# A change to a kernel

A Trainium2 kernel in raw Bass. Each change is traced through the code before it is run; then its result is given, and at the end why.

## The inputs

From the reference program:

~~~python
kernel_name = 'mk_adj_resnorm_d2_adj_r2_2f5a1f'
_drawn_inputs = setup_inputs
def setup_inputs(seed: int=0):
    np.random.seed(seed)
    _w = jnp.asarray
    def _rec_inputs():
        import jax
        import jax.numpy as jnp
        _gk = jax.random.key(seed)
        x = -9.806e-05 + 1 * jax.random.normal(jax.random.fold_in(_gk, 1), (4096, 64), jnp.float32)
        _a = jax.random.bernoulli(jax.random.fold_in(_gk, 2), 0.000488281, (4096, 4096))
        _a = jnp.logical_or(_a, jnp.swapaxes(_a, -1, -2))
        _a = jnp.logical_or(_a, jnp.eye(4096, dtype=bool))
        adj = _a.astype(jnp.int32)
        return (x, adj)
    x, adj = _rec_inputs()
    def _L0_gnn_setup():
        import jax, jax.numpy as jnp
        import numpy as np
        N = 4096
        D = 64
        NEG_INF = -9000000000000000.0
        LEAKY_SLOPE = 0.01
        key = jax.random.key(seed)
        k1, k2, k3 = jax.random.split(key, 3)
        h = jax.random.normal(k1, (N, D), dtype=jnp.float32)
        adj = jax.random.randint(k2, (N, N), 0, 2, dtype=jnp.int32)
        bound = float(np.sqrt(6.0 / (2 * D + 1)))
        a = jax.random.uniform(k3, (2 * D, 1), dtype=jnp.float32, minval=-bound, maxval=bound)
        return {'h': h, 'adj': adj, 'a': a}
    _L0_gnn_all = _L0_gnn_setup()
    _L0_gnn_in = {k: v for k, v in _L0_gnn_all.items() if k in ('a',)}
    del _L0_gnn_all
    def _L1_gnn_setup():
        import jax, jax.numpy as jnp
        import numpy as np
        ALPHA = 0.2
        NEG_INF = -9000000000000000.0
        key = jax.random.key(seed)
        k1, k2, k3, k4 = jax.random.split(key, 4)
        N, F_IN, F_OUT = (512, 64, 64)
        h = jax.random.normal(k1, (N, F_IN), dtype=jnp.float32)
        adj = jax.random.randint(k2, (N, N), 0, 2, dtype=jnp.int32)
        lim_W = 1.414 * np.sqrt(6.0 / (F_IN + F_OUT))
        W = jax.random.uniform(k3, (F_IN, F_OUT), minval=-lim_W, maxval=lim_W, dtype=jnp.float32)
        lim_a = 1.414 * np.sqrt(6.0 / (2 * F_OUT + 1))
        a = jax.random.uniform(k4, (2 * F_OUT, 1), minval=-lim_a, maxval=lim_a, dtype=jnp.float32)
        return {'h': h, 'adj': adj, 'W': W, 'a': a}
    _L1_gnn_all = _L1_gnn_setup()
    _L1_gnn_in = {k: v for k, v in _L1_gnn_all.items() if k in ('W', 'a')}
    del _L1_gnn_all
    return {'x': x, 'adj': adj, 'L0_gnn_a': _L0_gnn_in['a'], 'L1_gnn_W': _L1_gnn_in['W'], 'L1_gnn_a': _L1_gnn_in['a']}
def setup_inputs(seed=0):
    import zlib
    import numpy as np
    out = dict(_drawn_inputs(seed))
    spreads = {}
    factors = {}
    for name, (base, spread) in spreads.items():
        noise = np.random.default_rng([zlib.crc32(name.encode()), seed]).standard_normal(out[name].shape)
        drawn = base * np.exp(spread * noise) if base else spread * noise
        out[name] = jnp.asarray(drawn.astype(out[name].dtype))
    for name, factor in factors.items():
        out[name] = (out[name] * factor).astype(out[name].dtype)
    return out
~~~

## The kernel

This version passes the check below. Parts that the changes do not touch are left out, as marked.

~~~python
from contextlib import ExitStack
import concourse.bass as bass
from concourse import mybir
P = 128
N = 4096
F = 64
NQ = 8
TI = 4
KB = 8
NB = 4
ROWS = TI * P
KP = 2
NU = KB // KP
UW = KP * P
FD = F + 1
PD = F + 2
SPLIT = 3
WC = SPLIT * FD
SR = 4
MR = 2
SLOPE = (0.01, 0.2)
EPS = 1e-5
# ... lines 23 to 37 stand in the diff
ALU = mybir.AluOpType
ACT = mybir.ActivationFunctionType
# ... lines 40 to 42 left out
FP8 = mybir.dt.float8e4
E5M2 = mybir.dt.float8e5
I32 = mybir.dt.int32
U32 = mybir.dt.uint32
# ... lines 47 to 49 left out
def fast_attention(nc, x, adj, a0, w1, a1, x1_dram, out, flag, stored):
    with ExitStack() as ctx:
        def sb(name, shape, dt):
            return ctx.enter_context(nc.sbuf_tensor(name, shape, dt))
        def ps(name, shape, dt):
            return ctx.enter_context(nc.psum_tensor(name, shape, dt))
        def sem(name):
            return ctx.enter_context(nc.semaphore(name))
        mask_t = sb("mask_t", [P, NQ, NU, TI * P], U32)
        enc = sb("enc", [P, NU, TI, UW], F32)
        packs = sb("packs", [P, 2, TI, P], U32)
# ... lines 61 to 65 left out
        val = sb("val", [P, KB * NB, FD], F32)
        split = sb("split", [P, 2, NB, 2, 2, FD], F32)
# ... lines 68 to 74 left out
        ident = sb("ident", [P, P], F32)
# ... lines 76 to 84 left out
        bcol = sb("bcol", [P, 2, KB * NB], F32)
# ... lines 86 to 102 left out
        tb = ps("tb", [P, TI, P], F32)
        pg = ps("pg", [P, 512], F32)
        srcb = ps("srcb", [P, 2, 512], F32)
        x_landed = [sem(f"x_landed{i}") for i in range(XP)]
# ... lines 107 to 113 stand in the diff
        ident_zero = sem("ident_zero")
        ident_set = sem("ident_set")
# ... lines 116 to 123 left out
        d_mult = sem("d_mult")
        s_set = sem("s_set")
# ... lines 126 to 132 stand in the diff
        rows_turned = sem("rows_turned")
        xt_set = sem("xt_set")
# ... lines 135 to 147 left out
        w_prod = [sem(f"w_prod{i}") for i in range(2)]
        w_vec = sem("w_vec")
        w_act = sem("w_act")
        w_pool = sem("w_pool")
# ... lines 152 to 160 left out
        poss = sem("poss")
# ... lines 162 to 179 left out
        adj_v = adj.rearrange("(q p t) (u j) -> q u p t j", t=TI, p=P, u=NU)
        x_v = x.rearrange("(h q p t) d -> h p q (t d)", h=XP, t=TI, p=P)
# ... lines 182 to 196 stand in the diff
        pos32 = pos[:, :, :, :].rearrange("p r i b -> p r (i b)").bitcast(U32)
        neg8 = neg[:, :, :, :].bitcast(E5M2)
        pos8 = pos[:, :, :, :].bitcast(E5M2)
        part = scr[:, 0, :].rearrange("p (t s c) -> p t s c", t=TI, s=2)
        num = scr[:, 1, 0:TI * FD].rearrange("p (t c) -> p t c", t=TI)
        tmp = scr[:, 1, TI * FD:2 * TI * FD].rearrange("p (t c) -> p t c", t=TI)
# ... lines 203 to 207 left out
        def later(count):
            return not isinstance(count, int) or count > 0
# ... lines 210 to 212 left out
        def is_first(q):
            return isinstance(q, int) and q == 0
        def is_second(q):
            return isinstance(q, int) and q == 1
        def is_last_but_one(q):
            return isinstance(q, int) and q == NQ - 2
        def is_last(q):
            return isinstance(q, int) and q == NQ - 1
        def all_supertiles(eng, body):
            for layer in range(2):
                body(layer, 0)
                body(layer, 1)
                with eng.Fori(0, (NQ - 4) // 2) as i:
                    body(layer, 2 * i + 2)
# ... lines 227 to 260 stand in the diff
            if layer == 1 and is_first(q):
                eng.wait_ge(pdone[0], EPI[0] * NQ)
            elif later(q):
# ... lines 264 to 271 left out
            ops.tensor_tensor(num, num, tmp, ALU.add).then_inc(done, 1)
        def epilogue_empty_rows(eng, ops, layer, q, Q):
# ... lines 274 to 277 left out
            ops.tensor_scalar(zero_row, num[:, :, F], LEAST, None, ALU.is_lt).then_inc(done, 1)
            eng.wait_ge(done, base + 4)
            ops.tensor_tensor(den, num[:, :, F], zero_row, ALU.add).then_inc(done, 1)
            eng.wait_ge(mean_set, layer + 1)
            ops.tensor_tensor(tmpf, wide(zero_row, F), meanv[:, :].unsqueeze(1)
                                    .broadcast_to([P, TI, F]), ALU.mult).then_inc(done, 1)
            eng.wait_ge(done, base + 6)
            ops.tensor_tensor(numf, numf, tmpf, ALU.add).then_inc(done, 1)
        def epilogue_divide(eng, ops, layer, q, Q):
# ... lines 287 to 290 left out
            ops.tensor_tensor(numf, numf, wide(rden, F), ALU.mult).then_inc(done, 1)
            eng.wait_ge(done, base + 8)
            if layer == 1:
                apart(eng, q)
                ops.tensor_scalar(tmpf, numf, 0.0, None, ALU.min).then_inc(done, 1)
                eng.wait_ge(done, base + 9)
                apart(eng, q)
                ops.tensor_scalar(numf, numf, 0.0, None, ALU.max).then_inc(done, 1)
                eng.wait_ge(elu_exp, q + 1)
                apart(eng, q)
                ops.tensor_scalar(tmpf, tmpf, -1.0, None, ALU.add).then_inc(done, 1)
                eng.wait_ge(done, base + 11)
                ops.tensor_tensor(numf, numf, tmpf, ALU.add).then_inc(done, 1)
                eng.wait_ge(done, base + 12)
            if layer == 0:
                ops.tensor_tensor(numf, numf, val[:, TI * q:TI * q + TI, 0:F], ALU.add).then_inc(done, 1)
            else:
                eng.wait_ge(res_landed, 16 * (q + 1))
                ops.tensor_tensor(numf, numf, resid[:, :, :], ALU.add).then_inc(done, 1)
        def epilogue_norm(eng, ops, layer, q, Q):
# ... lines 311 to 318 left out
            ops.tensor_tensor(numf, numf, wide(mv[:, :, 0], F), ALU.subtract).then_inc(done, 1)
        def epilogue_end(eng, ops, layer, q, Q):
# ... lines 321 to 329 left out
            ops.tensor_tensor(xout[:, :, :], numf, wide(rstd, F), ALU.mult).then_inc(done, 1)
        block = ctx.enter_context(nc.Block())
# ... lines 332 to 357 left out
        def _(pool):
            nc.gpsimd.memset(ident[:, :], 0.0).then_inc(ident_zero, 1)
# ... lines 360 to 364 left out
            nc.gpsimd.affine_select(out=ident[:, :], in_=ident[:, :], compare_op=ALU.not_equal, fill=1.0,
                                    base=0, pattern=[[-1, P]], channel_multiplier=1).then_inc(ident_set, 1)
            nc.gpsimd.memset(val[:, :, F:FD], 1.0).then_inc(ones_col, 1)
# ... lines 368 to 382 stand in the diff
            for i in range(2):
                nc.gpsimd.tensor_copy(proj[i * F:(i + 1) * F, i, 0:F], wl1[i * F:(i + 1) * F, :]).then_inc(proj_low, 1)
# ... lines 385 to 387 left out
            nc.gpsimd.tensor_tensor(s_prod[:, TI:half], x_chunks[:, TI:half],
                                    att0[:, 0, :].unsqueeze(1).broadcast_to([P, half - TI, F]), ALU.mult)\
# ... lines 390 to 404 stand in the diff
                if layer == 0 and is_last(q):
                    groups = {3: (2,), 5: (3, 4, 5)}
                for k in range(KB):
                    for u in loads.get(k, ()):
                        load_adj(q + 1, u)
# ... lines 410 to 415 left out
            def change_layers():
                add_values(NQ - 2)
                pool.wait_ge(pdone[0], EPI[0] * NQ - 4)
                multiply(pool, nc.gpsimd, 1, 6)
                pool.wait_ge(pdone[0], EPI[0] * NQ - 3)
# ... lines 421 to 427 stand in the diff
                v = val[:, NB * g:NB * g + NB, 0:F]
                if g == 0:
# ... lines 430 to 435 left out
            for layer in range(2):
                for q in range(NQ):
                    if layer == 1 and is_first(q):
                        change_layers()
                    else:
# ... lines 441 to 447 stand in the diff
            nc.gpsimd.tensor_tensor(rstd, var, mhalf, ALU.pow).then_inc(rstd_end, 1)
        @block.scalar
        def _(act):
            for h in range(XP):
                act.dma_start(x_chunks[:, h * piece:(h + 1) * piece].rearrange("p (k b) d -> p k (b d)", b=NB), x_v[h])\
# ... lines 453 to 455 left out
            nc.scalar.copy(val[:, 0:half, 0:F], x_chunks[:, 0:half]).then_inc(val_set, 1)
            act.wait_ge(x_landed[2], 16)
            act.wait_ge(x_landed[3], 16)
            nc.scalar.copy(val[:, half:, 0:F], x_chunks[:, half:]).then_inc(val_set, 1)
            act.wait_ge(wt_turned, 1)
            nc.scalar.copy(wt[:, :], tb[0:F, 0, :]).then_inc(wt_copied, 1)
            def exps_of_d(layer, c0, c1, n):
                act.wait_ge(dcen_set, n + 1)
# ... lines 464 to 484 stand in the diff
                    act.wait_ge(projected, g)
                apart(act, g)
                nc.scalar.copy(xt[:, :, :], pg[:, 0:TI * F].rearrange("p (h i) -> p h i", i=P)).then_inc(xt_set, 1)
            def group_values(g):
# ... lines 489 to 493 left out
                nc.scalar.copy(vv[:, g, :, 0:F], v[:, :, 0:F]).then_inc(grp_set, 1)
                nc.scalar.copy(dd[:, g, :], v[:, :, F]).then_inc(grp_set, 1)
                nc.scalar.copy(scol[:, 1, g, :], v[:, :, F + 1]).then_inc(grp_set, 1)
# ... lines 497 to 499 left out
            def compare(layer, q, k):
                Q = NQ * layer + q
# ... lines 502 to 516 stand in the diff
            def body(layer, q):
                done = before(layer, q)
                for k in range(KB):
                    if layer == 1 and is_first(q) and k == KB - 1:
# ... lines 521 to 534 stand in the diff
                    if layer == 0 and is_second(q) and k == 0:
                        keep_parts(0, KB - 1)
                    if layer == 0 and is_second(q) and k == KB - 1:
                        exps_of_s(0, 2, NQ)
# ... lines 539 to 551 stand in the diff
                        if k == 0:
# ... lines 553 to 558 stand in the diff
                        exps_of_s(1, 0, NQ)
                    if layer == 0 and done is not None and k == 0 and not is_second(q):
# ... lines 561 to 575 left out
        @block.vector
        def _(dve):
            def look(n):
                dve.wait_ge(masked, n + 2)
# ... lines 580 to 608 stand in the diff
                                        WORD, None, ALU.bitwise_and).then_inc(masked, 1)
            def extract_first_lower():
# ... lines 611 to 617 stand in the diff
            def find_max(layer, chunks):
# ... lines 619 to 629 left out
            def clip_s(layer, q0, q1):
                flat, cs = scol[:, layer, q0:q1, :].rearrange("p q t -> p (q t)"), slice(TI * q0, TI * q1)
# ... lines 632 to 641 left out
            def set_scur(Q, layer, q):
# ... lines 643 to 654 stand in the diff
                nc.vector.tensor_tensor(w[:, :, :, 2, :], rest, top[:, :, :, 1, :], ALU.subtract)\
# ... lines 656 to 673 stand in the diff
                if layer == 1 and is_first(q):
                    dve.wait_ge(pdone[0], EPI[0] * (NQ - 1) + 2)
                elif later(q):
# ... lines 677 to 701 left out
            def judge():
                dve.wait_ge(looked, NU * NQ + 1)
# ... lines 704 to 727 left out
            def sum_d(h):
                dve.wait_ge(d_mult, h + 1)
                cs = slice(h * piece, (h + 1) * piece)
                nc.vector.tensor_reduce(dcol[:, 0, cs], d_prod[:, cs], AX.X, ALU.add).then_inc(d_set, 1)
            dve.wait_ge(x_landed[0], 16)
            times(0, piece, 1, d_prod).then_inc(d_mult, 1)
# ... lines 734 to 739 left out
            for h in range(1, XP):
                dve.wait_ge(x_landed[h], 16)
                times(h * piece, (h + 1) * piece, 1, d_prod).then_inc(d_mult, 1)
                sum_d(h)
            dve.wait_ge(d_set, XP)
# ... lines 745 to 747 left out
            for i in range(2):
                nc.vector.tensor_copy(proj[i * F:(i + 1) * F, i, F:PD], tb[i * F:(i + 1) * F, 1, 0:2])\
                    .then_inc(proj_set, 1)
# ... lines 751 to 757 stand in the diff
                done = before(1, 0)
                for k in range(KB):
                    if k == 7:
                        multiply(dve, nc.vector, 1, 7)
                        weigh(1, 7)
# ... lines 763 to 786 left out
            def body(layer, q):
# ... lines 788 to 792 left out
                for k in range(KB):
# ... lines 794 to 799 left out
                    positive(layer, q, k)
# ... lines 801 to 813 stand in the diff
                        if k % KP == 0:
                            pack(*next_pair(q, k // KP))
                        else:
                            extract(*next_pair(q, k // KP))
                    if done is not None and k == 0:
                        sum_parts(*done, range(TI // 2, TI))
                    if layer == 0 and is_first(q) and KP <= k < KB - 1:
                        weigh(0, k + 1)
                    if done is not None and done[0] == 0:
                        if k == 2:
# ... lines 824 to 835 stand in the diff
                            set_flag()
                    if layer == 1 and is_second(q) and k == 1:
                        take_mean(1)
                    if layer == 1 and is_second(q) and k == 3:
# ... lines 840 to 845 left out
                    if layer == 0 and is_second(q):
# ... lines 847 to 853 left out
                        if k == 4:
                            times(half, NQ * TI, 0, s_prod).then_inc(s_first, 1)
# ... lines 856 to 864 left out
                    if layer == 0 and is_last(q):
                        if k == 1:
                            dve.wait_ge(grp_set, 3 * (EARLY + 1))
# ... lines 868 to 870 left out
                    if layer == 0 and is_last_but_one(q):
                        if k == 0:
                            dve.wait_ge(grp_set, 3 * EARLY)
# ... lines 874 to 881 left out
            def finish():
# ... lines 883 to 895 left out
                def add_sides(t):
                    dve.wait_ge(side_scaled, t + 1)
                    nc.vector.scalar_tensor_tensor(num[:, t, :], part[:, t, 1, :], acol[:, 1, 1, q, t:t + 1],
                                                   num[:, t, :], ALU.mult, ALU.add).then_inc(tile_added, 1)
# ... lines 900 to 915 left out
                nc.vector.tensor_tensor(numf, numf, wide(rden, F), ALU.mult).then_inc(rows_end, 1)
# ... lines 917 to 924 left out
                for t in range(TI):
                    ins = nc.vector.bn_stats(bst[:, t, :], num[:, t, 0:F])
                ins.then_inc(rows_end, 1)
                dve.wait_ge(rows_end, 6)
                for t in range(TI):
                    ins = nc.vector.bn_aggr(mv[:, t, :], bst[:, t, :])
                ins.then_inc(rows_end, 1)
# ... lines 932 to 937 left out
                nc.vector.tensor_tensor(xout[:, :, :], numf, wide(rstd, F), ALU.mult).then_inc(out_end, 1)
            all_supertiles(dve, body)
# ... lines 940 to 954 stand in the diff
                    pe.wait_ge(signs, KB * (Q - 1))
                elif Q == 1:
                    pe.wait_ge(cmax_set, 1)
                for t in range(TI):
                    ins = nc.tensor.transpose(srcb[:, bank, t * P:(t + 1) * P], scur[:, t:t + 1].broadcast_to([P, P]),
                                              ident[:, :])
                ins.then_inc(spread, 1)
            def turn_stat(layer):
                pe.wait_ge(stat_set, layer + 1)
                nc.tensor.transpose(stat_bank(layer)[0:1, 0:P], stat[:, 0:1], ident[:, :]).then_inc(stat_turned, 1)
# ... lines 965 to 968 left out
            def turn_group(g):
# ... lines 970 to 977 left out
                for h in range(TI // 2):
                    ins = nc.tensor.transpose(pg[:, h * P:(h + 1) * P],
                                              xout[:, 2 * h:2 * h + 2, :].rearrange("p t d -> p (t d)"), ident[:, :])
                ins.then_inc(rows_turned, 1)
            def project_group(g):
                pe.wait_ge(xt_set, g + 1)
                for h in range(TI // 2):
                    ins = nc.tensor.matmul(pg[:, 2 * h * PD:2 * (h + 1) * PD], xt[:, h, :],
                                           proj[:, :, :].rearrange("p t c -> p (t c)"), start=True, stop=True)
                ins.then_inc(projected, 1)
            def products(layer, q, k, between):
                Q = NQ * layer + q
                u = KB * Q + k
                pe.wait_ge(poss, u + 1)
                apart(pe, q)
                if is_first(q):
                    pe.wait_ge(w_vec, WEIGH * (NQ * layer + k + 1))
                    if layer == 1 and k == KB - 1:
                        pe.wait_ge(w_pool, 1)
                    else:
                        pe.wait_ge(w_act, NQ * layer + k + 1)
                for t in range(TI):
                    if t == TI // 2:
                        between()
                    if k == 0 and later(Q):
# ... lines 1003 to 1009 stand in the diff
                            ins = nc.tensor.matmul(
                                acc[t][:, side * WC:(side + 1) * WC], m[:, t * P:(t + 1) * P, b],
                                wmov[:, layer, c, side * WC:(side + 1) * WC], start=first, stop=last, skip_group_check=True)
                    if k == KB - 1 and t < TI - 1:
                        ins.then_inc(acc_ready, 1)
# ... lines 1015 to 1021 stand in the diff
                            acc[t][:, side * WC:(side + 1) * WC], m[:, t * P:(t + 1) * P, b],
                            wmov[:, 1, c, side * WC:(side + 1) * WC], start=False, stop=last, skip_group_check=True)
                return ins
            def last_two_steps():
                u = KB * (2 * NQ - 1) + KB - 2
                pe.wait_ge(poss, u + 1)
                for t in range(TI // 2):
                    one_tile(t, KB - 2)
                pe.wait_ge(poss, u + 2)
# ... lines 1031 to 1036 left out
            def mean_pass(h):
                pe.wait_ge(x_landed[h], 16)
                ins = nc.tensor.matmul(pg[:, :], share[:, :].broadcast_to([P, P]), x_chunks[:, h * piece:(h + 1) * piece],
                                       start=h == 0, stop=h == XP - 1)
                if h == XP - 1:
                    ins.then_inc(mean_ps, 1)
# ... lines 1043 to 1046 left out
            nc.tensor.transpose(tb[0:F, 0, :], wl1[:, :], ident[:, :]).then_inc(wt_turned, 1)
            spread_rows(0, 0)
            pe.wait_ge(wt_copied, 1)
            nc.tensor.matmul(tb[:, 1, 0:2], wt[:, :], att1[:, :], start=True, stop=True).then_inc(wa_ready, 1)
            turn_stat(0)
# ... lines 1052 to 1058 stand in the diff
                done = before(layer, q)
                for k in range(KB):
# ... lines 1061 to 1067 stand in the diff
                            turn_pair(*next_pair(q, k // KP))
                        if layer == 0 and is_first(q) and k in MEAN_STEPS:
                            mean_pass(XP - len(MEAN_STEPS) + MEAN_STEPS.index(k))
                        if layer == 1 and is_second(q) and k == 0:
# ... lines 1072 to 1083 left out
                    if layer == 0 and is_last_but_one(q) and k == 1:
                        pe.wait_ge(grp_set, 3 * EARLY)
# ... lines 1086 to 1088 left out
                    if layer == 1 and is_last(q) and k == 6:
                        pe.wait_ge(ok_set, 2)
                        nc.tensor.transpose(pg[0:1, P:2 * P], ok[:, 0:1], ident[:, :]).then_inc(ok_turned, 1)
# ... lines 1092 to 1102 left out
def general_attention(nc, x, adj, a0, w1, a1, out):
# ... lines 1104 to 1107 left out
    with ExitStack() as ctx:
        def sb(name, shape, dt):
            return ctx.enter_context(nc.sbuf_tensor(name, shape, dt))
        def sem(name):
            return ctx.enter_context(nc.semaphore(name))
# ... lines 1113 to 1116 left out
        ident = sb("g_ident", [P, P], F32)
# ... lines 1118 to 1138 left out
        spread_ps = ctx.enter_context(nc.psum_tensor("g_spread_ps", [P, TI, P], F32))
        turn_ps = ctx.enter_context(nc.psum_tensor("g_turn_ps", [P, 2, TI, P], F32))
        sum_ps = ctx.enter_context(nc.psum_tensor("g_sum_ps", [P, F], F32))
# ... lines 1142 to 1155 left out
        adj_landed = sem("g_adj_landed")
# ... lines 1157 to 1173 left out
        block = ctx.enter_context(nc.Block())
# ... lines 1175 to 1217 left out
        def _(pe):
            pe.wait_ge(constants, 2)
            pe.wait_ge(landed, 16 * 4)
            for layer in range(2):
# ... lines 1222 to 1231 left out
                for g in range(G):
                    if layer or g:
                        pe.wait_ge(d_row_set, G * layer + g)
                    for t in range(TI):
                        c = TI * g + t
                        ins = nc.tensor.matmul(spread_ps[:, t, :], d_col[:, c:c + 1].broadcast_to([P, P]), ident[:, :],
                                               start=True, stop=True)
                    ins.then_inc(d_spread, 1)
                with pe.Fori(0, R) as r:
# ... lines 1241 to 1243 left out
                    def turn(g):
# ... lines 1245 to 1247 left out
                        for t in range(TI):
                            c = TI * g + t
                            ins = nc.tensor.transpose(turn_ps[:, g % 2, t, :], e[:, c * P:(c + 1) * P], ident[:, :])
                        ins.then_inc(w_turned, 1)
                    turn(0)
                    for g in range(G):
# ... lines 1254 to 1257 left out
                        for t in range(TI):
                            c = TI * g + t
                            ins = nc.tensor.matmul(sum_ps[:, :], pt[:, g % 2, t, :], values(layer)[:, c, :],
# ... lines 1261 to 1385 left out
~~~

## The check

Each version is built for the chip and then run in the instruction-level simulator with its race detector on. The run must end, and the outputs must be finite and agree with the reference within bounds. A version can fail by a data race, a semaphore race, a deadlock, NaN or inf, wrong values, a read of memory that it has not written, or a refusal by the build. The simulator fills memory that was never written with NaN and refuses most reads of bytes that still belong to an earlier tile.

## Change 1, to the kernel above

~~~diff
--- before.py
+++ after.py
@@ -23,15 +23,16 @@
 BELOW, ABOVE = -40.0, 20.0
 LEAST = 1e-30
 WORD = 0xFFFFFFFF
-NOT_BINARY = 0xD8D8D8D8
-UPPER, LOWER, LOWERED = 0xE0E0E0E0, 0x1C1C1C1C, 3
+NOT_BINARY = 0xC3C3C3C3
+NARROW = 0xC4C4C4C4
 BIT = (0x20202020, 0x04040404)
 WEAKER = 2.0 ** 7
 EPI = (13, 17)
 EARLY = 5
-LOOKS = (4, 5, 6)
-LATE_LOOKS = (2, 4, 5, 6)
-LATE = 12
+LATE_LOOKS = (0, 2, 3, 4, 5, 6)
+MIDDLE_LOOKS, LAST_LOOKS = (5, 6), 6 * 5
+LOADS = {1: 0, 2: 1, 6: 2, 7: 3}
+ORDER = ((0, 2, 1, 3, 4, 6, 5, 7), (0, 1, 2, 3, 4, 5, 6, 7))
 WEIGH = 2
 XP = 4
 MEAN_STEPS = (2, 4)
@@ -107,7 +108,7 @@
         val_set = sem("val_set")
         a_landed = sem("a_landed")
         w_landed = sem("w_landed")
-        adj_first = sem("adj_first")
+        adj_first = [sem(f"adj_first{i}") for i in range(KP)]
         adj_landed = [sem(f"adj_landed{i}") for i in range(NU)]
         res_landed = sem("res_landed")
         ones_set = sem("ones_set")
@@ -126,7 +127,6 @@
         proj_low = sem("proj_low")
         d_set = sem("d_set")
         looked = sem("looked")
-        lowered = sem("lowered")
         packed = sem("packed")
         turned = sem("turned")
         masked = sem("masked")
@@ -182,15 +182,16 @@
         x1_v = x1_dram.rearrange("(q p t) d -> q p (t d)", t=TI, p=P)
         out_v = out.rearrange("(q p t) d -> q p (t d)", t=TI, p=P)
         half, piece = NQ * TI // 2, NQ * TI // XP
-        def parts_of(layer, g):
-            return split[:, g % 2]
-        def weights_of(layer, g):
+        def parts_of(i):
+            return split[:, i % 2]
+        def weights_of(layer, i):
+            g = block_at(layer, i)
             return wmov[:, layer, NB * g:NB * g + NB]
-        def top_of(layer, g):
-            return parts_of(layer, g).rearrange("p b s r c -> p (b s r c)").bitcast(BF16)\
+        def top_of(i):
+            return parts_of(i).rearrange("p b s r c -> p (b s r c)").bitcast(BF16)\
                 .rearrange("p (b s r c h) -> p b s r c h", b=NB, s=2, r=2, h=2)[:, :, :, :, :, 1]
         lone_mean = enc[:, 0, 0, :].rearrange("p (t d) -> p t d", d=F)
-        enc8 = enc[:, :, :, :].bitcast(FP8)
+        enc8 = [enc[:, u, :, :].bitcast(E5M2 if u % 2 else FP8) for u in range(NU)]
         encw = enc[:, :, :, :].bitcast(U32)
         mask_pairs = mask_t[:, :, :, :].rearrange("p q u i -> p (q u) i")
         neg32 = neg[:, :, :, :].rearrange("p r i b -> p r (i b)").bitcast(U32)
@@ -227,34 +228,44 @@
                     body(layer, 2 * i + 3)
                 body(layer, NQ - 2)
                 body(layer, NQ - 1)
-        def pieces(q, u):
-            return NU * q + u + 2
-        def next_pair(q, u):
-            return (q, u + 1) if u < NU - 1 else (q + 1, 0)
+        def pieces(q, m):
+            return NU * q + m + 2
+        def next_pair(q, m):
+            return (q, m + 1) if m < NU - 1 else (q + 1, 0)
+        def block_at(layer, k):
+            return ORDER[layer][k]
+        def mask_at(block):
+            u, half = block // KP, block % KP
+            return KP * (u // 2) + half, u % 2
+        def landed_of(m):
+            return KP * (m // KP), m % KP
+        def is_weak(g):
+            return mask_at(g)[1] == 1
         def b_lots(layer, g):
             if layer == 0:
-                return 2 if g == 0 else 3
-            return 6 if g < EARLY else {EARLY: 9, EARLY + 1: 11, EARLY + 2: 14}[g]
+                return 3 if is_weak(g) else 2
+            return 6 if g < EARLY else {EARLY: 8, EARLY + 1: 11, EARLY + 2: 14}[g]
         def s_lots(layer, q):
             return 6 if layer else 2 if q < 2 else 4
         def before(layer, q):
             if is_first(q):
                 return None if layer == 0 else (0, NQ - 1, NQ - 1)
             return layer, q - 1, NQ * layer + q - 1
-        def multiply(eng, ops, layer, g):
-            n = NQ * layer + g
+        def multiply(eng, ops, layer, i):
+            n = NQ * layer + i
+            g = block_at(layer, i)
             cs = slice(NB * g, NB * g + NB)
             if layer == 1:
                 eng.wait_ge(grp_set, 3 * (g + 1))
-            elif g:
-                eng.wait_ge(poss, max(g - 1, 1))
+            elif i:
+                eng.wait_ge(poss, max(i - 1, 1))
             eng.wait_ge(b_set, b_lots(layer, g))
             if n > 1:
                 eng.wait_ge(w_vec, WEIGH * (n - 1))
                 eng.wait_ge(w_act, n - 1)
-            ops.tensor_tensor(parts_of(layer, g)[:, :, :, 0, :], val[:, cs, :].unsqueeze(2).broadcast_to([P, NB, 2, FD]),
+            ops.tensor_tensor(parts_of(i)[:, :, :, 0, :], val[:, cs, :].unsqueeze(2).broadcast_to([P, NB, 2, FD]),
                               bcol[:, :, cs].rearrange("p s b -> p b s").unsqueeze(3).broadcast_to([P, NB, 2, FD]),
-                              ALU.mult).then_inc(w_prod[g % 2], 1)
+                              ALU.mult).then_inc(w_prod[i % 2], 1)
         def epilogue_sums(eng, ops, layer, q, Q):
             done, base = pdone[layer], EPI[layer] * q
             numf, tmpf = num[:, :, 0:F], tmp[:, :, 0:F]
@@ -368,15 +379,19 @@
             nc.gpsimd.memset(proj[:, :, :], 0.0).then_inc(proj_zero, 1)
             pool.wait_ge(ones_set, 3)
             def load_adj(q, u):
+                if is_second(q):
+                    pool.wait_ge(turned, KP)
                 if later(q):
-                    pool.wait_ge(packed, pieces(q - 1, u))
-                nc.gpsimd.dma_start(enc8[:, u, :, :], adj_v[q, u]).then_inc(adj_landed[u], 16)
+                    pool.wait_ge(packed, NU * (q - 1) + KP * (u // 2) + 1)
+                nc.gpsimd.dma_start(enc8[u], adj_v[q, u]).then_inc(adj_landed[u], 16)
             pool.wait_ge(x_landed[0], 16)
             cut = P * NB
-            nc.gpsimd.dma_start(enc8[:, 0, :, 0:cut], adj_v[0, 0][:, :, 0:cut]).then_inc(adj_first, 16)
-            nc.gpsimd.dma_start(enc8[:, 0, :, cut:], adj_v[0, 0][:, :, cut:]).then_inc(adj_landed[0], 16)
+            for u in range(KP):
+                nc.gpsimd.dma_start(enc8[u][:, :, 0:cut], adj_v[0, u][:, :, 0:cut]).then_inc(adj_first[u], 16)
             pool.wait_ge(x_landed[2], 16)
-            for u in range(1, NU):
+            for u in range(KP):
+                nc.gpsimd.dma_start(enc8[u][:, :, cut:], adj_v[0, u][:, :, cut:]).then_inc(adj_landed[u], 16)
+            for u in range(KP, NU):
                 load_adj(0, u)
             pool.wait_ge(w_landed, 16 * 4)
             pool.wait_ge(proj_zero, 1)
@@ -390,15 +405,15 @@
                 .then_inc(s_next, 1)
             pool.wait_ge(val_set, 2)
             pool.wait_ge(ones_col, 1)
-            for g in range(KB):
-                multiply(pool, nc.gpsimd, 0, g)
-                if g % KP == 1:
-                    load_adj(1, g // KP)
+            for i in range(KB):
+                multiply(pool, nc.gpsimd, 0, i)
+                if i in LOADS:
+                    load_adj(1, LOADS[i])
             def body(layer, q):
                 done = before(layer, q)
                 stages = {0: epilogue_sums, 1: epilogue_empty_rows, 2: epilogue_divide, 4: epilogue_norm,
                           5: epilogue_end}
-                loads = {0: (0,), 2: (1,), 4: (2,), 6: (3,)} if layer == 0 and not (is_first(q) or is_last(q)) else {}
+                loads = {0: (0,), 1: (1,), 4: (2,), 5: (3,)} if layer == 0 and not (is_first(q) or is_last(q)) else {}
                 groups = {}
                 if layer == 0 and is_last_but_one(q):
                     groups = {3: (0,), 5: (1,)}
@@ -421,7 +436,7 @@
                 nc.gpsimd.tensor_tensor(rstd, var, mhalf, ALU.pow).then_inc(pdone[0], 1)
                 w = weights_of(1, 7).rearrange("p b (s c) -> p b s c", s=2)[:, :, :, 0:2 * FD]
                 pool.wait_ge(w_vec, WEIGH * (NQ + 7) + 1)
-                nc.gpsimd.tensor_copy(w, top_of(1, 7).rearrange("p b s r c -> p b s (r c)")).then_inc(w_pool, 1)
+                nc.gpsimd.tensor_copy(w, top_of(7).rearrange("p b s r c -> p b s (r c)")).then_inc(w_pool, 1)
                 add_values(NQ - 1)
             def add_values(g):
                 pool.wait_ge(grp_set, 3 * g + 1)
@@ -441,7 +456,7 @@
                         body(layer, q)
             pool.wait_ge(mean_set, 2)
             pool.wait_ge(lone_set, 1)
-            pool.wait_ge(packed, pieces(NQ - 1, NU - 1))
+            pool.wait_ge(packed, NU * NQ - 1)
             nc.gpsimd.tensor_tensor(lone_mean, wide(lone[:, :], F), meanv[:, :].unsqueeze(1).broadcast_to([P, TI, F]),
                                     ALU.mult).then_inc(lone_mean_set, 1)
             pool.wait_ge(var_end, 1)
@@ -464,21 +479,22 @@
                 nc.scalar.activation(bcol[:, 0, c0:c1], dcen[:, c0:c1], ACT.Exp).then_inc(b_set, 1)
                 nc.scalar.activation(bcol[:, 1, c0:c1], dcen[:, c0:c1], ACT.Exp, scale=SLOPE[layer])\
                     .then_inc(b_set, 1)
-            def even_out(c0, c1, sets):
-                g0, g1 = c0 // NB, c1 // NB
-                weak = bcol[:, :, :].rearrange("p s (g b) -> p s g b", b=NB)[:, :, g0 + 1 - g0 % 2:g1:2, :]
+            def even_out(weak, sets):
                 act.wait_ge(b_set, sets)
                 nc.scalar.activation(weak, weak, ACT.Copy, scale=WEAKER).then_inc(b_set, 1)
+            both_weak = bcol[:, :, :].rearrange("p s (h r) -> p s h r", h=2)[:, :, :, KP * NB:2 * KP * NB]
+            def weak_groups(g0, g1):
+                return bcol[:, :, NB * g0:NB * g1]
             def exps_of_s(layer, q0, q1):
                 act.wait_ge(scen_set, s_lots(layer, q0))
                 for side, scale in ((0, 1 - SLOPE[layer]), (1, SLOPE[layer] - 1)):
                     nc.scalar.activation(acol[:, layer, side, q0:q1, :].rearrange("p q t -> p (q t)"),
                                          scen[:, side, TI * q0:TI * q1], ACT.Exp, scale=scale).then_inc(a_set, 1)
-            def keep_parts(layer, g):
-                n = NQ * layer + g
-                w = weights_of(layer, g).rearrange("p b (s c) -> p b s c", s=2)[:, :, :, 0:2 * FD]
+            def keep_parts(layer, i):
+                n = NQ * layer + i
+                w = weights_of(layer, i).rearrange("p b (s c) -> p b s c", s=2)[:, :, :, 0:2 * FD]
                 act.wait_ge(w_vec, WEIGH * n + 1)
-                nc.scalar.copy(w, top_of(layer, g).rearrange("p b s r c -> p b s (r c)")).then_inc(w_act, 1)
+                nc.scalar.copy(w, top_of(i).rearrange("p b s r c -> p b s (r c)")).then_inc(w_act, 1)
             def copy_turned(g):
                 act.wait_ge(rows_turned, g + 1)
                 if later(g):
@@ -502,15 +518,14 @@
                 u = KB * Q + k
                 if k == 0:
                     act.wait_ge(spread, Q + 1)
-                    if layer == 0 and is_first(q):
-                        act.wait_ge(d_set, 1)
-                if layer == 0 and is_first(q) and k % KP == 0:
-                    act.wait_ge(d_set, k // KP + 1)
+                g = block_at(layer, k)
+                if layer == 0 and is_first(q):
+                    act.wait_ge(d_set, g // KP + 1)
                 if later(u - SR + 1):
                     act.wait_ge(mm_done, u - SR + 1)
                 apart(act, q)
                 for b in range(NB):
-                    c = NB * k + b
+                    c = NB * g + b
                     ins = nc.scalar.activation(neg[:, k % SR, :, b], srcb[:, q % 2, :], ACT.Sign,
                                                bias=dcol[:, layer, c:c + 1])
                 ins.then_inc(signs, 1)
@@ -521,14 +536,14 @@
                         copy_turned(NQ - 1)
                         group_values(NQ - 1)
                         exps_of_d(1, NB * (NQ - 1), NB * NQ, 4)
-                        even_out(NB * (NQ - 1), NB * NQ, 13)
+                        even_out(weak_groups(NQ - 1, NQ), 13)
                     compare(layer, q, k)
                     if layer == 0 and is_first(q):
                         if k == 0:
                             exps_of_d(0, 0, KB * NB, 0)
                         else:
                             if k == 1:
-                                even_out(0, KB * NB, 2)
+                                even_out(both_weak, 2)
                             keep_parts(0, k - 1)
                         if k == 6:
                             exps_of_s(0, 0, 2)
@@ -539,13 +554,12 @@
                     if layer == 0 and is_last_but_one(q):
                         if k == 3:
                             exps_of_d(1, 0, NB * EARLY, 1)
-                            even_out(0, NB * EARLY, 5)
+                            even_out(weak_groups(KP, 2 * KP), 5)
                         if k == 6:
                             keep_parts(1, 0)
                     if layer == 0 and is_last(q):
                         if k == 4:
                             exps_of_d(1, NB * EARLY, NB * (EARLY + 1), 2)
-                            even_out(NB * EARLY, NB * (EARLY + 1), 8)
                         if k == 6:
                             keep_parts(1, 2)
                     if layer == 1 and is_first(q):
@@ -553,6 +567,7 @@
                             group_values(NQ - 2)
                         if k == 2:
                             exps_of_d(1, NB * (NQ - 2), NB * (NQ - 1), 3)
+                            even_out(weak_groups(NQ - 2, NQ - 1), 10)
                         if k in (0, 1, 6):
                             keep_parts(1, {0: 4, 1: 5, 6: 6}[k])
                     if layer == 1 and is_second(q) and k == 1:
@@ -580,29 +595,21 @@
                 dve.wait_ge(looked, n + 1)
                 nc.vector.scalar_tensor_tensor(odd[:, :], mask_pairs[:, n, :], NOT_BINARY, odd[:, :],
                                                ALU.bitwise_and, ALU.bitwise_or).then_inc(looked, 1)
-            def lower(q, u, piece, made):
-                dve.wait_ge(adj_landed[u], 16 * (q + 1))
-                if later(piece - 1):
-                    dve.wait_ge(turned, piece - 1)
+            def pack(q, m):
+                u, half = landed_of(m)
+                for v in (u, u + 1):
+                    dve.wait_ge(adj_landed[v], 16 * (q + 1))
+                if later(NU * q + m - 1):
+                    dve.wait_ge(turned, NU * q + m)
                 apart(dve, q)
-                nc.vector.tensor_scalar(packs[:, (u + 1) % 2, :, :], encw[:, u, :, P:UW], LOWERED, LOWER,
-                                        ALU.logical_shift_right, ALU.bitwise_and)\
-                    .then_inc(made, 1)
-            def pack(q, u):
-                lower(q, u, pieces(q, u) - 1, lowered)
-                dve.wait_ge(lowered, NU * q + u)
-                nc.vector.scalar_tensor_tensor(packs[:, (u + 1) % 2, :, :], encw[:, u, :, 0:P], UPPER,
-                                               packs[:, (u + 1) % 2, :, :], ALU.bitwise_and, ALU.bitwise_or)\
+                nc.vector.scalar_tensor_tensor(packs[:, m % 2, :, :], encw[:, u + 1, :, half * P:(half + 1) * P], NARROW,
+                                               encw[:, u, :, half * P:(half + 1) * P], ALU.bitwise_and, ALU.bitwise_or)\
                     .then_inc(packed, 1)
-            def extract(q, u):
-                dve.wait_ge(turned, pieces(q, u))
+            def extract(q, m):
+                dve.wait_ge(turned, pieces(q, m))
                 apart(dve, q)
-                nc.vector.tensor_scalar(mask_t[:, q, u, :], tb[:, :, :].rearrange("p t i -> p (t i)").bitcast(U32),
+                nc.vector.tensor_scalar(mask_t[:, q, m, :], tb[:, :, :].rearrange("p t i -> p (t i)").bitcast(U32),
                                         WORD, None, ALU.bitwise_and).then_inc(masked, 1)
-            def pack_first_upper():
-                dve.wait_ge(adj_first, 16)
-                nc.vector.tensor_scalar(packs[:, 0, :, :], encw[:, 0, :, 0:P], UPPER, None, ALU.bitwise_and)\
-                    .then_inc(packed, 1)
             def extract_first_upper():
                 dve.wait_ge(turned, 1)
                 nc.vector.tensor_scalar(mask_t[:, 0, 0, :], tb[:, :, :].rearrange("p t i -> p (t i)").bitcast(U32),
@@ -611,7 +618,7 @@
                 dve.wait_ge(turned, 2)
                 dve.wait_ge(masked, 1)
                 nc.vector.scalar_tensor_tensor(mask_t[:, 0, 0, :],
-                                               tb[:, :, :].rearrange("p t i -> p (t i)").bitcast(U32), WORD,
+                                               tb[:, :, :].rearrange("p t i -> p (t i)").bitcast(U32), NARROW,
                                                mask_t[:, 0, 0, :], ALU.bitwise_and, ALU.bitwise_or).then_inc(masked, 1)
             def over_rows(a, tiles):
                 return a.unsqueeze(1).broadcast_to([P, tiles, F])
@@ -643,12 +650,12 @@
                 if later(Q):
                     dve.wait_ge(spread, Q)
                 nc.vector.tensor_copy(scur[:, :], scol[:, layer, q, :]).then_inc(scur_set, 1)
-            def weigh(layer, g):
-                n = NQ * layer + g
-                both, top = parts_of(layer, g), top_of(layer, g)
+            def weigh(layer, i):
+                n = NQ * layer + i
+                both, top = parts_of(i), top_of(i)
                 rest = both[:, :, :, 1, :]
-                w = weights_of(layer, g).rearrange("p b (s r c) -> p b s r c", s=2, r=SPLIT)
-                dve.wait_ge(w_prod[g % 2], n // 2 + 1)
+                w = weights_of(layer, i).rearrange("p b (s r c) -> p b s r c", s=2, r=SPLIT)
+                dve.wait_ge(w_prod[i % 2], n // 2 + 1)
                 nc.vector.tensor_tensor(rest, both[:, :, :, 0, :], top[:, :, :, 0, :], ALU.subtract)\
                     .then_inc(w_vec, 1)
                 dve.wait_ge(w_vec, WEIGH * n + 1)
@@ -656,18 +663,20 @@
                     .then_inc(w_vec, 1)
             def negative(layer, q, k):
                 u = KB * (NQ * layer + q) + k
+                m, bit = mask_at(block_at(layer, k))
                 dve.wait_ge(signs, u + 1)
                 if layer == 0:
-                    dve.wait_ge(masked, 1 if is_first(q) and k == 0 else pieces(q, k // KP))
-                nc.vector.scalar_tensor_tensor(neg32[:, k % SR, :], mask_t[:, q, k // KP, :], BIT[k % KP],
+                    dve.wait_ge(masked, 1 if is_first(q) and k == 0 else pieces(q, m))
+                nc.vector.scalar_tensor_tensor(neg32[:, k % SR, :], mask_t[:, q, m, :], BIT[bit],
                                                neg32[:, k % SR, :], ALU.bitwise_and, ALU.bitwise_and)\
                     .then_inc(negs, 1)
             def positive(layer, q, k):
                 u = KB * (NQ * layer + q) + k
+                m, bit = mask_at(block_at(layer, k))
                 if later(u - MR + 1):
                     dve.wait_ge(mm_done, u - MR + 1)
                 dve.wait_ge(negs, u + 1)
-                nc.vector.scalar_tensor_tensor(pos32[:, k % MR, :], mask_t[:, q, k // KP, :], BIT[k % KP],
+                nc.vector.scalar_tensor_tensor(pos32[:, k % MR, :], mask_t[:, q, m, :], BIT[bit],
                                                neg32[:, k % SR, :], ALU.bitwise_and, ALU.bitwise_xor)\
                     .then_inc(poss, 1)
             def sum_parts(layer, q, Q, tiles=range(TI)):
@@ -751,7 +760,6 @@
             spread_max(0)
             take_max(0)
             centre(0, 0, KB * NB)
-            pack_first_upper()
             extract_first_upper()
             weigh(0, 0)
             def change_layers():
@@ -801,13 +809,10 @@
                     if done is not None and k == 0:
                         sum_parts(*done, range(0, TI // 2))
                     if layer == 0 and is_first(q) and k < KP:
-                        if k == 0:
-                            lower(0, 0, 1, packed)
-                        else:
-                            pack(0, 1)
                         weigh(0, k + 1)
                         if k == 0:
                             extract_first_lower()
+                            pack(0, 1)
                         else:
                             extract(0, 1)
                     elif layer == 0 and not (is_last(q) and k >= KB - KP):
@@ -824,12 +829,11 @@
                             take_reciprocal(*done[0:2])
                         if k == 3:
                             take_stats(*done)
-                    if layer == 0 and not (is_first(q) or is_second(q) or is_last_but_one(q) or is_last(q)):
-                        if k in LOOKS:
-                            look(3 * q - 6 + LOOKS.index(k))
                     if layer == 1 and not is_first(q):
+                        if k in MIDDLE_LOOKS and is_second(q):
+                            look(LAST_LOOKS + MIDDLE_LOOKS.index(k))
                         if k in LATE_LOOKS and not (is_second(q) or is_last(q)):
-                            look(4 * q - 8 + (LATE + LATE_LOOKS.index(k)))
+                            look(6 * q - 12 + LATE_LOOKS.index(k))
                         if is_last(q) and k == 3:
                             judge()
                         if is_last(q) and k == KB - 1:
@@ -940,15 +944,18 @@
             finish()
         @block.tensor
         def _(pe):
-            def turn_masks(half, piece):
-                pe.wait_ge(packed, piece + 1)
+            def turn_words(words, piece):
                 if later(piece):
                     pe.wait_ge(masked, piece)
                 for t in range(TI):
-                    ins = nc.tensor.transpose(tb[:, t, :], packs[:, half, t, :].bitcast(F32), ident[:, :])
+                    ins = nc.tensor.transpose(tb[:, t, :], words[:, t, :], ident[:, :])
                 ins.then_inc(turned, 1)
-            def turn_pair(q, u):
-                turn_masks((u + 1) % 2, pieces(q, u) - 1)
+            def turn_first(i):
+                pe.wait_ge(adj_first[i], 16)
+                turn_words(enc[:, i, :, 0:P], i)
+            def turn_pair(q, m):
+                pe.wait_ge(packed, NU * q + m)
+                turn_words(packs[:, m % 2, :, :].bitcast(F32), pieces(q, m) - 1)
             def spread_rows(Q, bank):
                 pe.wait_ge(scur_set, Q + 1)
                 if later(Q - 1):
@@ -1003,7 +1010,7 @@
                         pe.wait_ge(acc_free, TI * (Q - 1) + t + 1)
                         apart(pe, q)
                     for b in range(NB):
-                        c = NB * k + b
+                        c = NB * block_at(layer, k) + b
                         for side, m in enumerate((pos8[:, k % MR], neg8[:, k % SR])):
                             first = k == 0 and b == 0 and side == 0
                             last = k == KB - 1 and b == NB - 1 and side == 1
@@ -1015,7 +1022,7 @@
                 ins.then_inc(mm_done, 1)
             def one_tile(t, k):
                 for b in range(NB):
-                    c = NB * k + b
+                    c = NB * block_at(1, k) + b
                     for side, m in enumerate((pos8[:, k % MR], neg8[:, k % SR])):
                         last = k == KB - 1 and b == NB - 1 and side == 1
                         ins = nc.tensor.matmul(
@@ -1052,7 +1059,7 @@
             spread_stat(0)
             pe.wait_ge(proj_set, 2)
             pe.wait_ge(proj_low, 2)
-            turn_masks(0, 0)
+            turn_first(0)
             mean_pass(1)
             def body(layer, q):
                 Q = NQ * layer + q
@@ -1061,7 +1068,7 @@
                     def between():
                         if layer == 0 and is_first(q) and k < KP:
                             if k == 0:
-                                turn_masks(1, 1)
+                                turn_first(1)
                             else:
                                 turn_pair(0, 1)
                         elif layer == 0 and k % KP == 0 and not (is_last(q) and k == KB - KP):
~~~

### Trace

**Step 1. The hunks in order.**
- Constants: `NOT_BINARY`, `NARROW`; `LOOKS`, `LATE`, `UPPER`, `LOWER` go; `LATE_LOOKS` grows to six; `MIDDLE_LOOKS, LAST_LOOKS = (5, 6), 30`; `LOADS`, `ORDER` are new.
- Semaphores: `adj_first` becomes a list of two; `lowered` goes.
- Views: `parts_of`, `top_of`, `weights_of` take a step index; `enc8` is a list, FP8 for even u and E5M2 for odd u.
- Helpers: `next_pair`, `block_at`, `mask_at`, `landed_of`, `is_weak`, `b_lots`, `multiply`.
- Pool: `load_adj` waits, first loads, load steps, the `packed` wait before `lone_mean`.
- Scalar engine: `even_out` columns, `d_set` wait, `keep_parts`, column c from `block_at`.
- Vector engine: `look`, `pack`, `extract`, first extracts, `negative`, `positive`, the look schedule.
- PE: `turn_words`, `turn_first`, `turn_pair`, column c of the matmuls.

**Step 2. Do the bytes still carry two blocks?** A cast of 1 gives 0x38 in FP8 e4 and 0x3C in E5M2. `pack` forms `(enc[u+1] & 0xC4) | enc[u]`. The odd unit leaves 0x04, the even one leaves 0x38, which has bit 0x20 and lacks 0x04. So `BIT[0]` sees the even unit and `BIT[1]` the odd one. Any 2 gives 0x40 and a negative gives 0x80, both inside 0xC3. Casting is done from the GpSimd queue, where the Trainium skill's DMA page says a cast must be issued. The encoding holds.

**Step 3. Do masks and blocks agree?** `landed_of(0)` is (0, 0): block 0 on bit 0, block 2 on bit 1. `mask_at(2)`: u=1, half=0, giving (0, 1). `landed_of(3)` is (2, 1): blocks 5 and 7; `mask_at(7)` gives (3, 1). Layer 0's order 0,2,1,3,4,6,5,7 uses mask k//2 at step k, so the wait `pieces(q, m)` meets each mask in the order it is made. The matmuls, Sign bias and weights all use `block_at`. Closed.

**Step 4. `b_set` and the weak groups.** Layer 0: two Exps make 2, `even_out(both_weak, 2)` makes 3; `both_weak` covers columns 8:16 and 24:32, groups 2, 3, 6, 7, as `is_weak` says. Layer 1: 4 and 5, evened to 6; group 5 makes 8 with no evening; group 6 makes 10, evened to 11; group 7 makes 13, evened to 14. `b_lots` returns 6, 8, 11, 14. Every count fits.

**Step 5. Packing and turning counts.** Mask (0,0) is not packed, so `pack(q, m)` leaves `packed` at 4q+m: (0,1) makes 1, (1,0) makes 4, (7,3) makes 31. `turn_pair` waits `NU * q + m`, equal. `turned` goes 1, 2 for the two first turns and 4q+m+2 afterwards, equal to `pieces`. The slot `packs[:, m % 2]` was last turned at linear index L-2, whose count is L, and `pack` waits `NU * q + m`, which is L. `lone_mean` waits `NU * NQ - 1`, 31, which is reached.

**Step 6. Can a load overwrite unread `enc` bytes?** `load_adj(1, 0)` waits `turned` 2, so both `turn_first` reads are finished, and `packed` 1, so `pack(0, 1)` is finished. For units 2 and 3 the wait is 3, left by `pack(0, 3)`. For q=4, units 0 and 1 wait 13, which is `pack(3, 1)`. `turn_first(i)` waits `adj_first[i]`, and `pack(0, 1)` reads only the second half, behind `adj_landed[0]` and `[1]` at 16. No unordered access appears.

**Step 7. Can layer 0 stop?** Vector at q=0, k=0 runs `weigh(0, 1)`, `extract_first_lower`, `pack(0, 1)`. The first needs Pool's multiply 1, which needs `poss` 1 and `b_set` 3; `positive` precedes it and the Scalar engine evens at k=1 without waiting on the Vector engine's later steps. `extract_first_lower` needs `turned` 2, issued inside `products(0, 0, 0)`, whose `w_act` 1 comes from `keep_parts(0, 0)`. `pack(1, 0)` at k=6 needs loads issued by Pool at i=1 and 2. The Pool load at i=6 needs `packed` 3, set at Vector k=4. Middle supertiles load at k=0, 1, 4, 5 behind packs of k=0 and k=4. The printed waits have no cycle here; lines 794 to 799 are left out.

**Step 8. The look schedule.** `look(n)` reads:
`dve.wait_ge(masked, n + 2)` then `dve.wait_ge(looked, n + 1)`, and increments `looked` by 1. It therefore accepts looks only in rising n from 0, with one initial increment. The old schedule gave 0..11 in layer 0 for q=2..5, then `4 * q - 8 + 12 + index` for q=2..6, which is 12..31. `judge` waits `NU * NQ + 1`, 33, which is one initial increment plus 32 looks.

The new schedule removes the layer 0 looks. In layer 1, `if k in MIDDLE_LOOKS and is_second(q): look(LAST_LOOKS + ...)` gives look(30) at q=1, k=5 and look(31) at k=6. The other line gives `6 * q - 12 + index`: q=2 makes 0..5, q=4 makes 12..17, q=6 makes 24..29. The set 0..31 is complete, but is its order rising?

`all_supertiles` calls `body(layer, 0)`, `body(layer, 1)`, then the `Fori` from q=2. Thus look(30) is the first look ever issued on the Vector queue.

**Step 9. Running it.** On reaching layer 1, q=1, k=5, `masked` stands at 33, so `masked` 32 passes. `looked` stands at 1. The next wait is `looked >= 31`. The increments that could raise it are look(0) to look(29), all behind this wait on the same in-order queue. Could a left-out line on another engine add the missing 30? The old arithmetic forbids it: 32 looks plus one initial is exactly the 33 that `judge` needs, and look(0) waits for 1. Could q=1 skip the branch? The argument is the integer 1, and `is_second(1)` is true while `is_first(1)` is false. The wait is never met.

**Step 10. What follows the stall.** The Vector engine stops, so `negs` and `poss` stop rising, the PE waits in `products`, `mm_done` stops, and the Scalar engine waits in `compare`. Pool waits on epilogue parts. Nothing clears it.

**Step 11. Weighing.** The encoding, block order, weak scaling, pack counts and load guards all close on printed lines. The looks do not: the last two are numbered 30 and 31 but are issued before 0, against a chain that demands rising order. This is certain on every schedule and nothing found precedes it. The forecast is a hang of the Vector engine in layer 1, second supertile, step 5.

Verdict before the run: it deadlocks (chance of passing: 4 in 100).

### Result

The version deadlocked.

~~~text
DeadlockException: Deadlock detected!
simulate(): machine quiescent with 45 timeline(s) still parked — deadlock:
  core 0 I-1422: parked on SemWait { wait: SyncWait { sync_type: semaphore, id: 164, ant_name: Some("mm_done"), wait_mode: sem_ge_reg, wait_value: None, wait_reg: Some("Activation_tmp_1419") }, receive_overhead_ns: 4 }
  core 0 I-2692: parked on SemWait { wait: SyncWait { sync_type: semaphore, id: 130, ant_name: Some("looked"), wait_mode: sem_ge_imm, wait_value: Some(31), wait_reg: None }, receive_overhead_ns: 7 }
  core 0 I-5874: parked on SemWait { wait: SyncWait { sync_type: semaphore, id: 163, ant_name: Some("poss"), wait_mode: sem_ge_imm, wait_value: Some(79), wait_reg: None }, receive_overhead_ns: 29 }
[cut]
~~~

## Trying a fix

Step 8 of the trace found this fault, and the message fits it: `looked` parked at 31 is the wait of `look(30)`, the first look issued. `poss` at 79 is then layer 1, q=1, k=6, likely the PE behind it. The numbering must follow issue order.

~~~diff
--- before.py
+++ after.py
@@ -31,5 +31,5 @@
 EARLY = 5
 LATE_LOOKS = (0, 2, 3, 4, 5, 6)
-MIDDLE_LOOKS, LAST_LOOKS = (5, 6), 6 * 5
+MIDDLE_LOOKS = (5, 6)
 LOADS = {1: 0, 2: 1, 6: 2, 7: 3}
 ORDER = ((0, 2, 1, 3, 4, 6, 5, 7), (0, 1, 2, 3, 4, 5, 6, 7))
@@ -832,7 +832,7 @@
                     if layer == 1 and not is_first(q):
                         if k in MIDDLE_LOOKS and is_second(q):
-                            look(LAST_LOOKS + MIDDLE_LOOKS.index(k))
+                            look(MIDDLE_LOOKS.index(k))
                         if k in LATE_LOOKS and not (is_second(q) or is_last(q)):
-                            look(6 * q - 12 + LATE_LOOKS.index(k))
+                            look(6 * q - 10 + LATE_LOOKS.index(k))
                         if is_last(q) and k == 3:
                             judge()
~~~

The looks of q=1 become 0 and 1, and q=2 to 6 give 2 to 31 in rising order, so every wait on `looked` follows its increment and `judge` still finds 33. All masks are extracted in layer 0, so `masked` at 33 covers every number. The places in the queue are unchanged. The risk left is a fault in the later part of layer 1, or wrong values, which the stall hid; the trace found no such fault. Chance of passing: 89 in 100.

The patched version passed the check.

The run confirms that with rising numbers nothing stops and the outputs agree; the patched version was not run on a chip. The patch cures the fault. All 32 looks stay at their steps, each on one mask, and no wait is added, so nothing of the change is given up except the name `LAST_LOOKS`. Another place to mend is the position: looks 30 and 31 could keep their numbers if issued in the last supertile before `judge()` at k=3.

## Why change 1 failed

The rule comes from the code: `look(n)` waits for `n + 1` on a count that only the earlier looks carry there, so looks must be issued in rising n. Before the change 0 to 11 came in layer 0 and 12 to 31 in layer 1. A chip would hang too (not run): the Trainium skill's page on hangs lists unsatisfiable semaphore waits as a cause, and the Vector queue is strict FIFO.

The trace in hindsight. Steps 8 and 9 decided it, and both hold. The starting 1 rests on a left-out increment, which step 9 inferred from `judge`. Step 7 left lines 794 to 799 open; the pass of the patched version, with those hunks unchanged, settles that layer 0 does not stop in the simulator.

To carry over. When a change moves or renumbers calls whose number n sets a wait on a count that the same calls raise, list the numbers in issue order on that queue, not only as a set, and check that each wait can be met by the calls before it, together with any increments from elsewhere that do not themselves wait for a later call on that queue.
